# A change to a kernel

A Trainium2 kernel in raw Bass. Each change is traced through the code before it is run; then its result is given, and at the end why.

## The inputs

From the reference program:

~~~python
kernel_name = 'mk_gnn_resnorm_d1_gnn_r8_6eca3b'
~~~

The reference program's inputs, by name, type and shape:

~~~text
x: float32 [6250, 160]
src: int32 [100000]
dst: int32 [100000]
edge_attr_3: float32 [100000, 3]
edge_attr_64: float32 [100000, 64]
node_vec1: float32 [6250, 1]
L0_gnn_ln1_w0: float32 [64]
L0_gnn_ln1_b0: float32 [64]
L0_gnn_ln1_w1: float32 [32]
L0_gnn_ln2_w0: float32 [64]
L0_gnn_ln2_b0: float32 [64]
L0_gnn_ln2_w1: float32 [32]
L0_gnn_msrc_ws: float32 [64, 64]
L0_gnn_msrc_wv: float32 [32, 32]
L0_gnn_mdst_ws: float32 [64, 64]
L0_gnn_mdst_bs: float32 [64]
L0_gnn_mdst_wv: float32 [32, 32]
L0_gnn_rw1: float32 [64, 64]
L0_gnn_rb1: float32 [64]
L0_gnn_rg1: float32 [64]
L0_gnn_rbe1: float32 [64]
L0_gnn_rw2: float32 [64, 64]
L0_gnn_rb2: float32 [64]
L0_gnn_rg2: float32 [64]
L0_gnn_rbe2: float32 [64]
L0_gnn_rw3: float32 [64, 224]
L0_gnn_roff: float32 [224]
L0_gnn_lin_ws: float32 [96, 128]
L0_gnn_lin_bs: float32 [128]
L0_gnn_lin_wv: float32 [128, 32]
L0_gnn_alpha_dot: float32 [8, 8]
L0_gnn_proj_ws: float32 [64, 64]
L0_gnn_proj_bs: float32 [64]
L0_gnn_proj_wv: float32 [32, 32]
L0_gnn_f1_ws: float32 [64, 192]
L0_gnn_f1_bs: float32 [192]
L0_gnn_f1_wv: float32 [32, 64]
L0_gnn_f2_ws: float32 [128, 64]
L0_gnn_f2_bs: float32 [64]
L0_gnn_f2_wv: float32 [64, 32]
~~~

## The kernel

This version passes the check below. Parts that the changes do not touch are left out, as marked.

~~~python
import concourse.bass as bass
from concourse import mybir
from contextlib import ExitStack
F32 = mybir.dt.float32
BF16 = mybir.dt.bfloat16
I32 = mybir.dt.int32
ALU = mybir.AluOpType
ACT = mybir.ActivationFunctionType
AX = mybir.AxisListType
N, E = 6250, 100000
C0, C1 = 64, 32
CV = 3 * C1
C = C0 + CV
H = 8
M0, M1 = 128, 64
P = 125
G = 8
# ... lines 18 to 23 left out
SUMS = H + C
R_MAX, R_DST = SUMS, SUMS + H
BIG = 1e30
# ... lines 27 to 43 stand in the diff
    ap = ap.unsqueeze(axis)
    shape = list(ap.shape)
    shape[axis] = n
    return ap.broadcast_to(shape)
def build(nc, inp, out):
    ctx = ExitStack()
    with ctx:
        def sb(name, shape, dt=F32):
            return ctx.enter_context(nc.sbuf_tensor(name, shape, dt))
# ... lines 53 to 59 left out
        ones3 = sb("ones3", [3, 128], BF16)
        bias3 = sb("bias3", [3, B_END], BF16)
        ln1 = sb("ln1", [CV, 3])
        ln2 = sb("ln2", [CV, 3])
        mlp_affine = sb("mlp_affine", [128, 8])
        w_node_s = sb("w_node_s", [C0, 128])
# ... lines 66 to 75 stand in the diff
        w_f1_v = sb("w_f1_v", [CV, 192])
        w_f2_s = sb("w_f2_s", [M0, C0])
        w_f2_v = sb("w_f2_v", [CV, 2, CV])
        minus_half = sb("minus_half", [P, 16])
        idx_all = sb("idx_all", [P, GROUPS, 2 * G], I32)
        dst_all = sb("dst_all", [P, GROUPS, G])
# ... lines 82 to 85 left out
        area = sb("area", [128, AREA])
        top = [0]
        def part(parts, *dims, dt=F32, reset=False):
            if reset:
                top[0] = 0
            n = 1
            for d in dims:
                n *= d
            words = n if dt != BF16 else (n + 1) // 2
            ap = area[0:parts, top[0]:top[0] + words]
            top[0] += words
            assert top[0] <= AREA, top[0]
            if dt != F32:
                ap = ap.bitcast(dt)
            names = "abcd"[:len(dims)]
            if len(dims) > 1:
                ap = ap.rearrange(f"p ({' '.join(names)}) -> p {' '.join(names)}",
                                  **{m: d for m, d in zip(names[1:], dims[1:])})
            return ap
        K = TILES // 100
# ... lines 106 to 124 left out
        bias_row = part(1, B_END)
        bias_rest = part(1, B_END)
        bias_parts = part(1, 3, B_END, dt=BF16)
# ... lines 128 to 139 stand in the diff
        x_sum = part(P, NT)
        x_mean = part(P, NT)
# ... lines 142 to 174 left out
        dst_row = [part(P, G, P, dt=I32) for q in (0, 1)]
        dst_th = [part(G * H, P, dt=I32) for q in (0, 1)]
        idx = [part(P, 2 * G, dt=I32) for q in (0, 1)]
        dst_col = [part(P, G) for q in (0, 1)]
        rhat = [part(P, G, RDIR) for q in (0, 1)]
# ... lines 180 to 186 left out
        mlp_y = part(128, 4, P)
        h1_t = part(128, 4, P)
# ... lines 189 to 198 stand in the diff
        run_mask = part(G * H, P + 1)
        run_fwd = part(G * H, P)
# ... lines 201 to 209 stand in the diff
        last_max = part(100, K, HALF)
        chan = part(HALF, 2, TILES)
# ... lines 212 to 223 left out
        ps = [ctx.enter_context(nc.psum_tensor(f"ps{i}", [128, 512], F32)) for i in range(8)]
        PM = ps[0]
        PR, PW, PT, PL, PO = ps[1], ps[2], (ps[3], ps[4]), (ps[5], ps[6]), ps[7]
# ... lines 227 to 239 left out
        def W(name):
            return inp["L0_gnn_" + name]
        S = {}
        for name in (
            "zeroed", "weights_loaded", "weight_step", "bias_moved", "consts_made", "nat_loaded", "nat_cast",
            "cols_turned", "cols_kept", "vec_step", "vec_root", "search_step", "search_ready", "search_loaded",
            "x_loaded_0", "x_loaded_1", "norm_step", "x_var_ready", "x_rstd_ready", "x_norm_ready", "node_turned",
            "affine_ready", "node_projected", "table_ready", "stored_0", "stored_1",
# ... lines 248 to 254 stand in the diff
            "rows_ready", "rows_stored_0", "rows_stored_1",
            "last_loaded", "last_spread", "last_turned", "last_copied", "carry_step", "carry_exp_in", "carry_exp", "carry_done",
# ... lines 257 to 264 left out
        def done(h, q, lag, n, k, back=0):
            return h * (2 * n) + ((q - lag) * n + k + 1 - back)
        def turn(h, q, lag, n=16):
            return h * n + ((q - lag) // 2 + 1) * n
        def wait(eng, name, count):
            if isinstance(count, int) and count <= 0:
                return
            eng.wait_ge(S[name], count)
        def alone(eng, name, count):
            wait(eng, name, count)
            if not isinstance(count, int):
                eng.sem_inc(S["waits_passed"])
# ... lines 277 to 295 left out
            eng.drain().then_inc(S[name], 1)
            eng.wait_ge(S[name], 5)
# ... lines 298 to 304 stand in the diff
        def _(sp):
            def load(dst, src):
                sp.dma_start(dst, src, allow_slow_non_contiguous=True).then_inc(S["weights_loaded"], 16)
                loads[0] += 1
            def row(name):
                return W(name).unsqueeze(0)
# ... lines 311 to 315 left out
            for w, b, v, dst in (("ln1_w0", "ln1_b0", "ln1_w1", ln1), ("ln2_w0", "ln2_b0", "ln2_w1", ln2)):
                load(dst[0:C0, 0:1], W(w).unsqueeze(1))
                load(dst[0:C0, 1:2], W(b).unsqueeze(1))
                for d in range(3):
                    load(dst[C1 * d:C1 * (d + 1), 2:3], W(v).unsqueeze(1))
            load(w_node_s[:, 0:64], W("msrc_ws"))
            load(w_node_s[:, 64:128], W("mdst_ws"))
            for d in range(3):
# ... lines 324 to 331 stand in the diff
                         W("proj_wv").rearrange("(h k) n -> k h n", k=4)[k])
            for k in range(8):
                load(w_proj_s[8 * k:8 * k + 8, :], W("proj_ws").rearrange("(h k) n -> k h n", k=8)[k])
            for half in (0, 1):
                rows = slice(64 * half, 64 * half + 64)
                load(w_mlp[rows, 0, rows], W("rw1"))
                load(w_mlp[rows, 1, rows], W("rw2"))
                for c, v in enumerate(("rg1", "rbe1", "rg2", "rbe2")):
# ... lines 340 to 349 stand in the diff
                load(bias_row[:, B_MLP2 + 64 * t:B_MLP2 + 64 * t + 64], row("rb2"))
            for t in range(2):
                for at, lo, hi in W_ORDER:
                    load(bias_row[:, B_W + W_TILE * t + at:B_W + W_TILE * t + at + hi - lo], row("roff")[:, lo:hi])
            load(bias_row[:, B_PROJ:B_PROJ + 64], row("proj_bs"))
# ... lines 355 to 363 left out
            sp.wait_ge(S["weight_step"], WEIGHT_STEPS)
# ... lines 365 to 381 left out
            def step(h, q, live):
                if live(-1):
                    alone(sp, "es_turned", done(h, q, 1, 1, 0))
                    sp.dma_start(es_in[1 - q], es_v[h * 2 + (q + 1)]).then_inc(S[f"es_loaded_{1 - q}"], 16)
                if live(4):
                    alone(sp, "rows_ready", done(h, q, 4, G // 2, G // 2 - 1))
                    alone(sp, "max_kept", done(h, q, 4, 2, 1))
# ... lines 389 to 395 stand in the diff
                        S[f"meta_loaded_{1 - q}"], 16)
# ... lines 397 to 424 left out
        def _(pool):
# ... lines 426 to 490 left out
        def _(act):
            barrier(act, "prologue_over")
            def affine(u, w, count):
                wait(act, "node_turned" if w is ln1 else "tile_turned", count)
                nc.scalar.activation(tile_s[0:C0, u], PT[u][0:C0, 0:P], ACT.Identity, bias=w[0:C0, 1:2],
                                     scale=w[0:C0, 0:1]).then_inc(S["affine_ready" if w is ln1 else "tile_copied"], 1)
                nc.scalar.activation(tile_v[0:CV, u, 0], PT[u][0:CV, P:2 * P], ACT.Copy,
                                     scale=w[0:CV, 2:3]).then_inc(S["affine_ready" if w is ln1 else "tile_copied"], 1)
            def node_step(h, q, more):
                for t in range(NT):
                    u = (q * NT + t) % 2
                    wait(act, "node_projected", done(h, q, 0, NT, t, back=2))
# ... lines 503 to 506 left out
                    nc.scalar.copy(table[q][:, t], PL[u][0:P, 0:2 * C]).then_inc(S["table_ready"], 1)
            node_groups(act, node_step)
            barrier(act, "node_pass_over")
            def step(h, q, live):
                for j in range(G):
                    if live(0) and j == 0:
                        wait(act, "mlp_out", done(h, q, 1, 2, 0))
                        wait(act, "es_turned", done(h, q, 0, 1, 0))
                        nc.scalar.copy(es_t, PM[:, 0:4 * P].rearrange("p (a e) -> p a e", a=4)).then_inc(
                            S["es_copied"], 1)
                    if live(0) and j in (1, 4):
                        wait(act, "mlp_ss_ready", done(h, q, 0, 2, j // 4, back=1))
# ... lines 519 to 521 left out
                    if live(0) and j in (3, 6):
                        k = j // 6
                        wait(act, "mlp_h_ready", done(h, q, 0, 2, k, back=1))
                        wait(act, "mlp_turned", done(h, q, 0, 2, k))
                        turned = PM[:, 0:4 * P].rearrange("p (a e) -> p a e", a=4)
                        nc.scalar.activation(mlp_tanh, turned, ACT.Tanh, bias=mlp_affine[:, 5 + 2 * k:6 + 2 * k],
                                             scale=mlp_affine[:, 4 + 2 * k:5 + 2 * k]).then_inc(S["mlp_act_ready"], 1)
                        nc.scalar.activation(mlp_y, turned, ACT.Identity, bias=mlp_affine[:, 1 + 2 * k:2 + 2 * k],
                                             scale=mlp_affine[:, 2 * k:1 + 2 * k]).then_inc(S["mlp_act_ready"], 1)
                    lag, k = behind(j, LAG_SUM)
                    if live(lag) and k % 2 == 1:
# ... lines 533 to 535 left out
                        wait(act, "sums_ready", done(h, q, lag, G, k))
                        nc.scalar.copy(run_rows[r][:, k - 1:k + 1, 0:SUMS],
                                       PO[0:P, 0:2 * SUMS].rearrange("p (t c) -> p t c", t=2)).then_inc(
                            S["rows_ready"], 1)
                    lag, k = behind(j, LAG_T)
# ... lines 541 to 558 stand in the diff
            barrier(act, "edge_pass_over")
# ... lines 560 to 563 left out
            def last_pass(h, q, more):
                wait(act, "merge_in", done(h, q, 0, 1, 0))
                nc.scalar.activation(piece_e, piece_d, ACT.Exp).then_inc(S["merge_exp"], 1)
                for t in range(NT):
                    u = (q * NT + t) % 2
                    wait(act, "tile_turned", done(h, q, 0, 3 * NT, t))
                    wait(act, "projected", done(h, q, 0, NT, t, back=2) if t >= 2 else 0)
                    nc.scalar.copy(tile_s[0:C0, u], PT[u][0:C0, 0:P]).then_inc(S["tile_copied"], 1)
                    nc.scalar.copy(tile_v[0:CV, u, 0], PT[u][0:CV, P:2 * P]).then_inc(S["tile_copied"], 1)
                for t in range(NT):
                    u = (q * NT + t) % 2
                    wait(act, "f1_ready", done(h, q, 0, NT, t, back=2) if t >= 2 else 0)
                    affine(u, ln2, done(h, q, 0, 3 * NT, NT + t))
                    wait(act, "ff_scaled", done(h, q, 0, NT, t))
                    wait(act, "ff_ready", done(h, q, 0, 2 * NT, 2 * t + 1, back=4))
                    nc.scalar.activation(ff_t[:, u], ff_g[:, u, 0:192], ACT.Tanh, scale=0.5).then_inc(S["ff_tanh"], 1)
                for t in range(NT):
                    u = (q * NT + t) % 2
                    wait(act, "tile_turned", done(h, q, 0, 3 * NT, 2 * NT + t))
                    wait(act, "f2_ready", done(h, q, 0, NT, t, back=2) if t >= 2 else 0)
                    nc.scalar.copy(tile_s[:, u], PT[u][:, 0:P]).then_inc(S["tile_copied"], 1)
                    nc.scalar.copy(tile_v[0:CV, u], PT[u][0:CV, P:3 * P].rearrange("p (a e) -> p a e", a=2)).then_inc(
# ... lines 586 to 588 left out
        def _(pe):
            def mm(o, lhs_t, rhs, start=False, stop=False):
                return nc.tensor.matmul(o, lhs_t, rhs, start=start, stop=stop)
            def turn_tile(o, i, n):
                return nc.tensor.transpose(o, i, ident[0:n, 0:n])
            def bias(o, at, n, stop=False):
                return mm(o, ones3[:, 0:P], bias3[:, at:at + n], start=True, stop=stop)
            pe.wait_ge(S["consts_made"], 5)
            pe.wait_ge(S["nat_cast"], 2)
            for c in range(6):
                for b in range(4):
                    k = (c % 2) * 4 + b
                    nat = nat_f[:, c // 2, k] if c < 4 else spread(nat_f[:, 1, k, 0:1], 2, P)[:, 0, :]
                    turned = turn_tile(ps[c][0:P, 100 * b:100 * b + 100], nat, 100)
                turned.then_inc(S["cols_turned"], 1)
            pe.wait_ge(S["nat_loaded"], 48)
            for c in range(6):
# ... lines 606 to 608 left out
                for b in range(4):
                    turned = turn_tile(bank[0:P, 100 * b:100 * b + 100], nat_v[:, (c % 2) * 4 + b, :, c // 2], 100)
# ... lines 611 to 614 left out
            def node_step(h, q, more):
                for t in range(NT + 1):
# ... lines 617 to 622 left out
                    if t > 0:
                        u = (q * NT + t - 1) % 2
                        wait(pe, "affine_ready", done(h, q, 0, 2 * NT, 2 * t - 1))
                        wait(pe, "table_ready", done(h, q, 0, NT, t - 1, back=2))
# ... lines 627 to 631 left out
                        mm(o[:, C + C0:2 * C], tile_v[0:CV, u, 0], w_node_v[:, CV:2 * CV], stop=True).then_inc(
# ... lines 633 to 635 left out
            def mlp(h, q, k, j):
# ... lines 637 to 641 left out
                wait(pe, "mlp_n_ready", done(h, q, 0, 2, k, back=1))
# ... lines 643 to 646 left out
            def step(h, q, live):
                for j in range(G):
                    if live(0) and j == 0:
                        wait(pe, "mlp_act_ready", done(h, q, 1, 4, 3))
                        wait(pe, f"es_loaded_{q}", turn(h, q, 0))
                        for a in range(4):
                            turned = turn_tile(PM[:, P * a:P * a + P],
                                               es_in[q][:, 2 * a:2 * a + 2].rearrange("p t c -> p (t c)"), P)
                        turned.then_inc(S["es_turned"], 1)
# ... lines 656 to 659 left out
                    if live(0) and j in (3, 6):
# ... lines 661 to 666 left out
                        for a in range(4):
                            turned = turn_tile(PM[:, P * a:P * a + P],
                                               mlp_n[:, 2 * a:2 * a + 2].rearrange("p t c -> p (t c)"), P)
                        turned.then_inc(S["mlp_turned"], 1)
                    if live(1) and j % 2 == 0:
                        r = 1 - q
                        wait(pe, "prods_ready", done(h, q, 1, 2 * G, 2 * j - 1))
                        wait(pe, "mlp_h_ready", done(h, q, 1, 2, 1))
                        bias(PW[0:P, 0:2 * W_TILE], B_W, 2 * W_TILE)
                        last_mm = mm(PW[0:P, 0:2 * W_TILE], h2_t[r][:, j // 2], w3[:, :], stop=True)
                        last_mm.then_inc(S["w_ready"], 1)
# ... lines 678 to 703 stand in the diff
                        u = k % 2
# ... lines 705 to 717 stand in the diff
                    if live(2) and j == 5:
                        alone(pe, "max_ready", done(h, q, 2, 1, 0))
                        turn_tile(run_b, run_max, G * H).then_inc(S["max_turned"], 1)
# ... lines 721 to 724 left out
            for b in range(K // 4):
                for k in range(4):
                    cols = slice(100 * k, 100 * k + 100)
                    rows = last[:, 4 * b + k]
# ... lines 729 to 731 left out
                    turned = turn_tile(ps[6 + b][0:HALF, cols], spread(rows[:, R_DST:R_DST + 1], 2, HALF)[:, 0, :], 100)
                turned.then_inc(S["last_turned"], 1)
            pe.wait_ge(S["carry_done"], 1)
            for k in range(K):
                o = ps[k]
                col = scan_x.rearrange("p x (a k) -> p x k a", k=K)[:, :, k]
                turn_tile(o[0:100, 0:HALF], col[:, 0], HALF)
                turn_tile(o[0:100, HALF:SUMS], col[0:SUMS - HALF, 1], SUMS - HALF)
                turn_tile(o[0:100, R_MAX:R_MAX + H], scan_m[0:H].rearrange("p (a k) -> p k a", k=K)[:, k], H).then_inc(S["carry_turned"], 1)
            barrier(pe, "carry_over")
            def last_pass(h, q, more):
# ... lines 743 to 748 left out
                def turn_agg(t, u):
                    if t == 0:
                        wait(pe, "agg_ready", done(h, q, 0, 1, 0))
                    wait(pe, "tile_copied", done(h, q, 0, 6 * NT, 2 * t - 1, back=2))
                    turn_tile(PT[u][0:CV, P:2 * P], agg[:, t, H + C0:SUMS], P)
                    turn_tile(PT[u][0:C0, 0:P], agg[:, t, H:H + C0], P).then_inc(S["tile_turned"], 1)
                def project(t, u):
# ... lines 756 to 760 left out
                    mm(o[:, C0:C], tile_v[0:CV, u, 0], w_proj_v[:, :], stop=True).then_inc(S["projected"], 1)
                def turn_norm(t, u):
# ... lines 763 to 765 left out
                    wait(pe, "tile_copied", done(h, q, 0, 6 * NT, 2 * NT + 2 * t - 1, back=2))
                    turn_tile(PT[u][0:CV, P:2 * P], x_norm[0][:, t, C0:C], P)
                    turn_tile(PT[u][0:C0, 0:P], x_norm[0][:, t, 0:C0], P).then_inc(S["tile_turned"], 1)
# ... lines 769 to 799 left out
        def _(dve):
# ... lines 801 to 803 left out
                def link(ins):
                    count[0] += 1
                    ins.then_inc(S[name], 1)
                    dve.wait_ge(S[name], count[0])
# ... lines 808 to 816 left out
            for c in range(4):
                dve.wait_ge(S["cols_turned"], c + 1)
                at = c * 4
# ... lines 820 to 842 left out
            v.tensor_tensor(rh[:, :, 0:3], flat, spread(vec_inv, 2, 3), ALU.mult).then_inc(S["vec_step"], 1)
# ... lines 844 to 848 left out
            with dve.Fori(0, NODE_GROUPS) as i:
                links = [0]
                def search(ins):
                    links[0] += 1
                    ins.then_inc(S["search_step"], 1)
                    dve.wait_ge(S["search_step"], i * SEARCH_STEPS + links[0])
# ... lines 855 to 867 left out
            dve.wait_ge(S["weights_loaded"], 16 * LOADS)
# ... lines 869 to 877 left out
            link(v.tensor_scalar(w_f2_v[:, :, :], w_f2_v[:, :, :], 0.5, None, ALU.mult))
            link(v.tensor_scalar(mlp_affine[:, 4:8], mlp_affine[:, 0:4], 0.5, None, ALU.mult))
            mlp_bias = bias_row[:, B_MLP1:B_W].rearrange("p (l t c) -> p l t c", l=2, t=G)
            link(v.tensor_reduce(bias_mean, mlp_bias, AX.X, ALU.add))
# ... lines 882 to 900 stand in the diff
            link(v.tensor_tensor(bias_row, bias_rest, bias_parts[:, 1], ALU.subtract))
            link(v.tensor_copy(bias_parts[:, 2], bias_row))
# ... lines 903 to 920 left out
            def node_step(h, q, more):
                links = [0]
                def link(ins):
                    links[0] += 1
                    ins.then_inc(S["norm_step"], 1)
                    dve.wait_ge(S["norm_step"], h * (2 * NORM_STEPS) + (q * NORM_STEPS + links[0]))
# ... lines 927 to 930 left out
                assert links[0] == NORM_STEPS, links[0]
            node_groups(dve, node_step)
# ... lines 933 to 940 stand in the diff
                    p = j // 2
# ... lines 942 to 946 left out
                    if j == 0 and live(1):
# ... lines 948 to 953 stand in the diff
                    r = 1 - q
                    pair = slice(2 * p, 2 * p + 2)
                    mv = feat[:, :, C0:C]
                    if ea and j % 2 == 0:
                        if p == 0:
                            wait(dve, f"gathered_{r}", turn(h, q, 1, 16 * 2 * G))
                        wait(dve, "prods_ready", done(h, q, 1, 2 * G, 4 * p - 1))
                        wait(dve, "dots_in", done(h, q, 1, G // 2, p - 1))
# ... lines 962 to 974 stand in the diff
                            wait(dve, "rhat_ready", done(h, q, 1, 1, 0))
                        wait(dve, "sum_ready", done(h, q, 1, G // 2, p))
                        wait(dve, "dots_ready", done(h, q, 1, G // 2, p - 1))
# ... lines 978 to 1033 stand in the diff
                        wait(dve, "mlp_var_ready", done(h, q, 0, 2, k, back=1))
                        wait(dve, "mlp_squared", done(h, q, 0, 2, k))
                        v.tensor_reduce(mlp_ss, mlp_sq, AX.X, ALU.add).then_inc(S["mlp_ss_ready"], 1)
                        wait(dve, "mlp_rstd_ready", done(h, q, 0, 2, k, back=1))
# ... lines 1038 to 1040 left out
                    if live(0) and j in (2, 5):
                        k = j // 5
                        wait(dve, "mlp_turned", done(h, q, 0, 2, k, back=1))
# ... lines 1044 to 1046 left out
                    if live(0) and j in (3, 6):
# ... lines 1048 to 1051 left out
                        else:
                            wait(dve, "w_ready", done(h, q, 2, G // 2, G // 2 - 1))
# ... lines 1054 to 1060 stand in the diff
                        wait(dve, f"meta_loaded_{q}", turn(h, q, 2, 32))
                        v.tensor_tensor(run_ne[:, 0:P - 1], dst_th[q][:, 1:P], dst_th[q][:, 0:P - 1],
# ... lines 1063 to 1078 left out
                    if live(2) and j == 6:
                        wait(dve, "prob_ready", done(h, q, 3, 1, 0))
                        wait(dve, "max_turned", done(h, q, 2, 1, 0))
                        back = run_b.rearrange("p (t h) -> p t h", t=G)
                        v.tensor_tensor(logit_d, logit[q], back, ALU.subtract).then_inc(S["logit_d_ready"], 1)
                        wait(dve, f"rows_stored_{q}", turn(h, q, 4))
                        v.tensor_copy(run_rows[q][:, :, R_MAX:R_MAX + H], back).then_inc(S["max_kept"], 1)
                        wait(dve, "cols_ready", done(h, q, 2, 1, 0))
# ... lines 1087 to 1095 stand in the diff
            link = chain("carry_step")
            def by_tile(ap):
                return ap.rearrange("p (a k) -> p a k", k=K)
            dve.wait_ge(S["last_loaded"], 16)
            v.tensor_copy(last_max.rearrange("p t (k h) -> p t k h", h=H),
                          spread(last[:, :, R_MAX:R_MAX + H], 2, HALF // H)).then_inc(S["last_spread"], 1)
# ... lines 1102 to 1141 left out
            def last_pass(h, q, more):
                links = [0]
                def link(ins):
                    links[0] += 1
                    ins.then_inc(S["last_step"], 1)
                    dve.wait_ge(S["last_step"], h * (2 * LAST_STEPS) + (q * LAST_STEPS + links[0]))
# ... lines 1148 to 1234 left out
~~~

## The check

Each version is built for the chip and then run in the instruction-level simulator with its race detector on. The run must end, and the outputs must be finite and agree with the reference within bounds. A version can fail by a data race, a semaphore race, a deadlock, NaN or inf, wrong values, a read of memory that it has not written, or a refusal by the build. The simulator fills memory that was never written with NaN and refuses most reads of bytes that still belong to an earlier tile. The race detector takes semaphore waits and drains, with what follows from them, as order. Queue order serves between TensorE's matmuls and transposes, except in the row-tile case below; on another engine it does not order a compute instruction's write after an earlier compute instruction's read, whatever the distance. It also counts as data races, when nothing orders them, two engines on one PSUM bank and 32-partition quadrant, reads included; two matmuls from different row tiles of one tiling mode into one bank and quadrant; and two Pool instructions in which different Q7 cores both read or both write the same 16 partitions, the cores being counted from each operand's start partition. A wait on an engine's compute instruction covers its earlier compute instructions. Most reads of SBUF or PSUM bytes last written under another tensor's name are refused, padding included.

## Change 1, to the kernel above

~~~diff
--- before.py
+++ after.py
@@ -27,17 +27,25 @@
 EPS = 1e-5
 SQ3 = 3.0 ** 0.5
 SQ2 = 2.0 ** 0.5
-B_NODE, B_MLP1, B_MLP2, B_W, B_LIN, B_PROJ, B_F1, B_F2, B_END = 0, 320, 832, 1344, 1792, 2208, 2368, 2560, 2720
+B_NODE, B_MLP1, B_MLP2, B_W, B_PROJ, B_F1, B_F2, B_END = 0, 320, 832, 1344, 1792, 1952, 2144, 2304
 W_TILE = 224
-PROD = 352
-LIN = 416
+PROD = 4 * 128
+ONE, REST = C0 + C1, 128
+LIN = 328
+LIN_S = 200
 MSG = LIN - 64
-PAY = SUMS + 3 * CV
+PAY = SUMS + CV
 RDIR = 7
 LAG_T, LAG_LIN, LAG_ATT, LAG_PAY, LAG_SUM = 2, 3, 4, 16, 17
 W_ORDER = ((0, 0, 64), (64, 160, 192), (96, 64, 128), (160, 128, 160), (192, 192, 224))
 PIECES = 16 * 2 * NT
-LOADS, WEIGHT_STEPS, SEARCH_STEPS, NORM_STEPS, LAST_STEPS = 109, 31, 12, 9, 25
+LOADS, WEIGHT_STEPS, SEARCH_STEPS, NORM_STEPS, LAST_STEPS = 112, 31, 12, 9, 25
+REST_BLOCKS = ((0, 0, C0, CV, SQ3),) + tuple(
+    (C0 + C1 * b, lo, lo + C1, C1 * d, factor)
+    for b, (lo, d, factor) in enumerate(
+        [(C0, d, 1.0) for d in range(3)]
+        + [(C0 + C1, (d + 2) % 3, SQ3 / SQ2) for d in range(3)]
+        + [(C0 + C1, (d + 1) % 3, SQ3 / SQ2) for d in range(3)]))
 CARRY_ROWS = 2 + 8
 PEEL, LOOP_END, STEPS = 6, GROUPS - 2, GROUPS + 4
 def spread(ap, axis, n):
@@ -66,10 +74,8 @@
         w_node_v = sb("w_node_v", [CV, 192])
         w_mlp = sb("w_mlp", [128, 2, 128])
         w3 = sb("w3", [128, 2 * W_TILE])
-        w_lin = sb("w_lin", [CV, 192])
-        w_a = sb("w_a", [C0, C1])
-        w_b = sb("w_b", [CV, CV])
-        w_c = sb("w_c", [CV, CV])
+        w_lin = sb("w_lin", [128, LIN_S])
+        w_rest = sb("w_rest", [128, 3, 128])
         w_proj_s = sb("w_proj_s", [C0, C0])
         w_proj_v = sb("w_proj_v", [CV, CV])
         w_f1_s = sb("w_f1_s", [C0, 192])
@@ -128,12 +134,9 @@
         bias_mean = part(1, 2, G)
         mlp_mean = part(128, 2)
         w3_raw = part(128, 2 * W_TILE)
-        lin_raw = part(CV, 128)
-        adot = part(CV, 64)
-        linv_a = part(C0, C1)
-        linv_b = part(CV, CV)
-        linv_c = part(CV, CV)
-        lin_b_raw = part(1, 128)
+        lin_raw = part(CV + 1, 128)
+        adot = part(CV + 1, 64)
+        raw_rest = part(128, 3, C1)
         x_in = [part(P, NT, C, reset=(q == 0)) for q in (0, 1)]
         x_sq = part(P, NT, C)
         x_norm = [part(P, NT, C) for q in (0, 1)]
@@ -189,10 +192,11 @@
         h2_t = [part(128, 4, P) for q in (0, 1)]
         feat = part(P, 2, C + C1)
         dot_in = part(P, 2, CV)
+        prod_u = part(P, 2, CV)
         prod = [part(P, 2, PROD) for q in (0, 1)]
-        prod_t = [part(CV, 4, P) for q in (0, 1)]
-        att_tanh = [part(P, 64) for q in (0, 1)]
-        att_u = [part(P, 64) for q in (0, 1)]
+        prod_t = [part(128, 4, P) for q in (0, 1)]
+        att_tanh = [part(P, 2, 64) for q in (0, 1)]
+        att_u = part(P, 2, 64)
         msg = [part(P, G, MSG) for q in (0, 1)]
         logit = [part(P, G, H) for q in (0, 1)]
         run_ne = part(G * H, P)
@@ -201,9 +205,9 @@
         run_max = part(G * H, P)
         logit_d = part(P, G, H)
         prob = [part(P, G, H) for q in (0, 1)]
-        prob_r = [part(P, G, RDIR, H) for q in (0, 1)]
-        eq = [part(P, P) for q in (0, 1)]
-        pay = [part(P, PAY) for q in (0, 1)]
+        prob_r = [part(P, G, 3, H) for q in (0, 1)]
+        eq = [part(P, 2, P) for q in (0, 1)]
+        pay = [part(P, 2, PAY) for q in (0, 1)]
         run_rows = [part(P, G, ROW) for q in (0, 1)]
         HALF = 88
         last = part(100, K, ROW, reset=True)
@@ -248,7 +252,7 @@
             "es_loaded_0", "es_loaded_1", "meta_loaded_0", "meta_loaded_1", "gathered_0", "gathered_1",
             "idx_ready", "rhat_ready", "es_turned", "es_copied", "mlp_out", "mlp_squared", "mlp_ss_ready",
             "mlp_var_ready", "mlp_rstd_ready", "mlp_n_ready", "mlp_turned", "mlp_act_ready", "mlp_h_ready",
-            "edge_consts", "sum_ready", "dots_in", "dots_ready", "w_ready", "prods_ready", "prods_turned",
+            "edge_consts", "sum_ready", "dots_in", "dots_ready", "w_ready", "cross_in", "prods_ready", "prods_turned",
             "prods_copied", "lin_ready", "att_tanh_ready", "msg_ready", "att_u_ready", "logits_ready",
             "cols_ready", "run_ne_ready", "mask_ready", "logits_turned", "fwd_ready", "max_ready", "max_turned",
             "max_kept", "logit_d_ready", "prob_ready", "prob_r_ready", "eq_ready", "pay_ready", "sums_ready",
@@ -298,7 +302,7 @@
         def one(g):
             return bass.ds(g, 1)
         loads = [0]
-        ZERO_TILES = (w_mlp[:, :, :], w3_raw, w_node_v[:, :], linv_b, linv_c, w_proj_v[:, :], w_f1_v[:, :], w_f2_v[:, :, :], bias_row)
+        ZERO_TILES = (w_mlp[:, :, :], w3_raw, w_node_v[:, :], w_lin[:, :], w_rest[:, :, :], w_proj_v[:, :], w_f1_v[:, :], w_f2_v[:, :, :], bias_row)
         ZEROED = len(ZERO_TILES) + 1
         block = ctx.enter_context(nc.Block())
         @block.sync
@@ -324,8 +328,6 @@
                 rows = slice(C1 * d, C1 * (d + 1))
                 load(w_node_v[rows, C1 * d:C1 * (d + 1)], W("msrc_wv"))
                 load(w_node_v[rows, CV + C1 * d:CV + C1 * (d + 1)], W("mdst_wv"))
-                load(linv_b[rows, C1 * d:C1 * (d + 1)], W("lin_wv")[64:96, :])
-                load(linv_c[rows, C1 * d:C1 * (d + 1)], W("lin_wv")[96:128, :])
                 load(w_f1_v[rows, M1 * d:M1 * (d + 1)], W("f1_wv"))
                 for k in range(4):
                     load(w_proj_v[C1 * d + 8 * k:C1 * d + 8 * k + 8, C1 * d:C1 * (d + 1)],
@@ -340,10 +342,11 @@
                     load(mlp_affine[rows, c:c + 1], W(v).unsqueeze(1))
                 for at, lo, hi in W_ORDER:
                     load(w3_raw[rows, W_TILE * half + at:W_TILE * half + at + hi - lo], W("rw3")[:, lo:hi])
-            load(lin_raw, W("lin_ws"))
-            load(adot, W("alpha_dot").rearrange("(x h) k -> x (h k)", x=1).broadcast_to([CV, 64]))
-            load(linv_a, W("lin_wv")[0:64, :])
-            load(lin_b_raw, row("lin_bs"))
+            load(lin_raw[0:CV], W("lin_ws"))
+            load(adot, W("alpha_dot").rearrange("(x h) k -> x (h k)", x=1).broadcast_to([CV + 1, 64]))
+            for at, lo, hi, _, _ in REST_BLOCKS:
+                load(raw_rest[at % 128:at % 128 + hi - lo, at // 128], W("lin_wv")[lo:hi, :])
+            load(lin_raw[CV:CV + 1, :], row("lin_bs"))
             load(bias_row[:, B_NODE + C:B_NODE + C + 64], row("mdst_bs"))
             for t in range(G):
                 load(bias_row[:, B_MLP1 + 64 * t:B_MLP1 + 64 * t + 64], row("rb1"))
@@ -389,7 +392,7 @@
                     sp.dma_start(runs_v[h * 2 + (q - 4)], run_rows[q]).then_inc(S[f"rows_stored_{q}"], 16)
                 if live(1):
                     alone(sp, "run_ne_ready", done(h, q, 3, 1, 0))
-                    alone(sp, "eq_ready", done(h, q, 3, G, G - 1))
+                    alone(sp, "eq_ready", done(h, q, 3, G // 2, G // 2 - 1))
                     sp.dma_start(dst_row[1 - q], dst_row_v[h * 2 + (q - 1)].broadcast_to([P, G * P])
                                  .rearrange("p (t e) -> p t e", t=G)).then_inc(S[f"meta_loaded_{1 - q}"], 16)
                     sp.dma_start(dst_th[1 - q], dst_th_v[h * 2 + (q - 1)].broadcast_to([G, H, P])).then_inc(
@@ -541,18 +544,18 @@
                     if live(lag):
                         wait(act, "lin_ready", done(h, q, lag, G, k, back=2))
                         wait(act, "prods_turned", done(h, q, lag, G, k))
-                        nc.scalar.copy(prod_t[k % 2], PT[k % 2][0:CV, 0:4 * P].rearrange("p (a e) -> p a e", a=4)
+                        nc.scalar.copy(prod_t[k % 2], PT[k % 2][:, 0:4 * P].rearrange("p (a e) -> p a e", a=4)
                                        ).then_inc(S["prods_copied"], 1)
                     lag, k = behind(j, LAG_LIN)
                     if live(lag):
-                        wait(act, "att_u_ready", done(h, q, lag, G, k, back=2))
+                        wait(act, "att_u_ready", done(h, q, lag, G // 2, k // 2, back=2))
                         wait(act, "lin_ready", done(h, q, lag, G, k))
-                        nc.scalar.activation(att_tanh[k % 2], PL[k % 2][0:P, 0:64], ACT.Tanh, scale=0.5).then_inc(
+                        nc.scalar.activation(att_tanh[k // 2 % 2][:, k % 2], PL[k % 2][0:P, 0:64], ACT.Tanh, scale=0.5).then_inc(
                             S["att_tanh_ready"], 1)
-                        wait(act, "pay_ready", done(h, q, lag + 2, 5 * G, 5 * k + 4))
+                        wait(act, "pay_ready", done(h, q, lag + 2, G, 2 * (k // 2) + 1))
                         nc.scalar.copy(msg[(q - lag) % 2][:, k], PL[k % 2][0:P, 64:LIN]).then_inc(S["msg_ready"], 1)
                     if live(2) and j == 6:
-                        wait(act, "pay_ready", done(h, q, 4, 5 * G, 5 * G - 1))
+                        wait(act, "pay_ready", done(h, q, 4, G, G - 1))
                         wait(act, "logit_d_ready", done(h, q, 2, 1, 0))
                         nc.scalar.activation(prob[q], logit_d, ACT.Exp).then_inc(S["prob_ready"], 1)
             steps(act, step)
@@ -678,26 +681,22 @@
                     lag, k = behind(j, LAG_SUM)
                     if live(lag):
                         u = k % 2
-                        wait(pe, "eq_ready", done(h, q, lag, G, k))
-                        wait(pe, "pay_ready", done(h, q, lag, 5 * G, 5 * k + 4))
+                        r = k // 2 % 2
+                        wait(pe, "eq_ready", done(h, q, lag, G // 2, k // 2))
+                        wait(pe, "pay_ready", done(h, q, lag, G, 2 * (k // 2) + 1))
                         if u == 0:
                             wait(pe, "rows_ready", done(h, q, lag, G // 2, k // 2 - 1))
                         o = PO[0:P, SUMS * u:SUMS * (u + 1)]
-                        v = o[:, SUMS - CV:SUMS]
-                        a, plus, minus = (pay[u][:, SUMS + CV * n:SUMS + CV * (n + 1)] for n in range(3))
-                        mm(o, eq[u], pay[u][:, 0:SUMS], start=True)
-                        mm(v, eq[u], a)
-                        mm(v[:, 0:2 * C1], eq[u], plus[:, C1:CV])
-                        mm(v[:, 2 * C1:CV], eq[u], plus[:, 0:C1])
-                        mm(v[:, C1:CV], eq[u], minus[:, 0:2 * C1])
-                        mm(v[:, 0:C1], eq[u], minus[:, 2 * C1:CV], stop=True).then_inc(S["sums_ready"], 1)
+                        mm(o, eq[r][:, u], pay[r][:, u, 0:SUMS], start=True)
+                        mm(o[:, SUMS - CV:SUMS], eq[r][:, u], pay[r][:, u, SUMS:PAY], stop=True).then_inc(
+                            S["sums_ready"], 1)
                     lag, k = behind(j, LAG_T)
                     if live(lag):
                         wait(pe, "prods_ready", done(h, q, lag, 2 * G, 4 * (k // 2) + 3))
                         wait(pe, "prods_copied", done(h, q, lag, G, k, back=2))
-                        for a, lo in enumerate((0, 96, 160, 256)):
-                            turned = turn_tile(PT[k % 2][0:CV, P * a:P * a + P],
-                                               prod[(k // 2) % 2][:, k % 2, lo:lo + CV], P)
+                        for a in range(4):
+                            turned = turn_tile(PT[k % 2][:, P * a:P * a + P],
+                                               prod[(k // 2) % 2][:, k % 2, 128 * a:128 * a + 128], P)
                         turned.then_inc(S["prods_turned"], 1)
                     lag, k = behind(j, LAG_LIN)
                     if live(lag):
@@ -705,13 +704,12 @@
                         wait(pe, "prods_copied", done(h, q, lag, G, k))
                         wait(pe, "msg_ready", done(h, q, lag, G, k, back=2))
                         o = PL[u][0:P, :]
-                        bias(o[:, 0:LIN], B_LIN, LIN)
-                        mm(o[:, 0:192], prod_t[u][:, 0], w_lin[:, :])
-                        mm(o[:, 192:288], prod_t[u][:, 2], w_b[:, :])
-                        mm(o[:, 288:320], prod_t[u][0:C0, 1], w_a[:, :])
-                        mm(o[:, 320:416], prod_t[u][:, 3], w_c[:, :], stop=True).then_inc(S["lin_ready"], 1)
+                        mm(o[:, 0:LIN_S], prod_t[u][:, 0], w_lin[:, :], start=True)
+                        mm(o[:, LIN_S:LIN], prod_t[u][:, 1], w_rest[:, 0])
+                        mm(o[:, LIN_S:LIN], prod_t[u][:, 2], w_rest[:, 1])
+                        mm(o[:, LIN_S:LIN], prod_t[u][:, 3], w_rest[:, 2], stop=True).then_inc(S["lin_ready"], 1)
                     if live(2) and j == 4:
-                        wait(pe, "logits_ready", done(h, q, 2, G, G - 1))
+                        wait(pe, "logits_ready", done(h, q, 2, G // 2, G // 2 - 1))
                         wait(pe, "logit_d_ready", done(h, q, 3, 1, 0))
                         alone(pe, "max_kept", done(h, q, 3, 2, 1))
                         turn_tile(run_t, logit[q].rearrange("p t h -> p (t h)"), P).then_inc(S["logits_turned"], 1)
@@ -882,19 +880,16 @@
             link(v.tensor_scalar(bias_mean, bias_mean, 1.0 / 64, None, ALU.mult))
             for l in (0, 1):
                 link(v.tensor_tensor(mlp_bias[:, l], mlp_bias[:, l], spread(bias_mean[:, l], 2, 64), ALU.subtract))
-            lin_bias = bias_row[:, B_LIN:B_LIN + LIN]
-            for o, raw, dot in ((w_lin[:, :], lin_raw, adot), (lin_bias, lin_b_raw, adot[0:1, :])):
-                link(v.tensor_copy(o[:, 0:64], raw[:, 0:64]))
-                link(v.scalar_tensor_tensor(o[:, 64:128], raw[:, 0:64], 0.4, dot, ALU.mult, ALU.mult))
-                link(v.tensor_copy(o[:, 128:192].rearrange("p (k h) -> p k h", k=8),
-                                   raw[:, 64:128].rearrange("p (h k) -> p k h", h=H)))
-            link(v.tensor_scalar(w_a[:, :].rearrange("p (k h) -> p k h", k=4),
-                                 linv_a.rearrange("p (h k) -> p k h", h=H), SQ3, None, ALU.mult))
-            for o, raw, factor in ((w_b, linv_b, 1.0), (w_c, linv_c, SQ3 / SQ2)):
-                for d in range(3):
-                    link(v.tensor_scalar(o[:, C1 * d:C1 * (d + 1)].rearrange("p (k h) -> p k h", k=4),
-                                         raw[:, C1 * d:C1 * (d + 1)].rearrange("p (h k) -> p k h", h=H),
-                                         factor, None, ALU.mult))
+            link(v.tensor_copy(w_lin[0:CV + 1, 0:64], lin_raw[:, 0:64]))
+            link(v.scalar_tensor_tensor(w_lin[0:CV + 1, 64:128], lin_raw[:, 0:64], 0.4, adot, ALU.mult, ALU.mult))
+            link(v.memset(w_lin[ONE:ONE + 1, 128:128 + H], 1.0))
+            link(v.tensor_copy(w_lin[0:CV + 1, 128 + H:LIN_S].rearrange("p (k h) -> p k h", k=8),
+                               lin_raw[:, 64:128].rearrange("p (h k) -> p k h", h=H)))
+            for at, lo, hi, col, factor in REST_BLOCKS:
+                rows = slice(at % 128, at % 128 + hi - lo)
+                link(v.tensor_scalar(w_rest[rows, at // 128, col:col + C1].rearrange("p (k h) -> p k h", k=4),
+                                     raw_rest[rows, at // 128].rearrange("p (h k) -> p k h", h=H),
+                                     factor, None, ALU.mult))
             link(v.tensor_copy(bias_parts[:, 0], bias_row))
             link(v.tensor_tensor(bias_rest, bias_row, bias_parts[:, 0], ALU.subtract))
             link(v.tensor_copy(bias_parts[:, 1], bias_rest))
@@ -933,8 +928,13 @@
             barrier(dve, "node_pass_over")
             v.memset(run_mask, -BIG).then_inc(S["edge_consts"], 1)
             for q in (0, 1):
+                v.memset(prod[q], 0.0).then_inc(S["edge_consts"], 1)
+            for q in (0, 1):
                 v.memset(run_rows[q], 0.0).then_inc(S["edge_consts"], 1)
-            dve.wait_ge(S["edge_consts"], 3)
+            dve.wait_ge(S["edge_consts"], 5)
+            for q in (0, 1):
+                v.memset(prod[q][:, :, ONE:ONE + 1], 1.0).then_inc(S["edge_consts"], 1)
+            dve.wait_ge(S["edge_consts"], 7)
             v.tensor_copy(idx[0], idx_all[:, 0, :]).then_inc(S["idx_ready"], 1)
             def step(h, q, live):
                 for j in range(G):
@@ -948,6 +948,7 @@
                         r = 1 - q
                         wait(dve, "prob_r_ready", done(h, q, 3, 1, 0))
                         wait(dve, "dots_in", done(h, q, 3, G // 2, G // 2 - 1))
+                        wait(dve, "prods_ready", done(h, q, 3, 2 * G, 2 * G - 1))
                         v.tensor_copy(rhat[r], rhat_all[:, one(h * 2 + (q - 1))].rearrange(
                             "p x t c -> p (x t) c")).then_inc(S["rhat_ready"], 1)
                     ea = live(1)
@@ -962,13 +963,15 @@
                         v.tensor_tensor(feat[:, :, 0:C], got_s[r][:, pair], got_d[r][:, pair], ALU.add).then_inc(
                             S["sum_ready"], 1)
                     plag, pk = behind(j, LAG_PAY)
-                    pr, pu = (q - plag) % 2, pk % 2
-                    if live(plag):
+                    pr, pu = (q - plag) % 2, pk // 2 % 2
+                    paying = live(plag) and pk % 2 == 0
+                    pays = slice(pk, pk + 2)
+                    if paying:
                         if pk == 0:
                             wait(dve, f"meta_loaded_{pr}", turn(h, q, plag, 32))
                             wait(dve, "cols_ready", done(h, q, plag, 1, 0))
-                        wait(dve, "sums_ready", done(h, q, plag, G, pk, back=2))
-                        v.tensor_scalar(eq[pu], dst_row[pr][:, pk], dst_col[pr][:, pk:pk + 1], None,
+                        wait(dve, "sums_ready", done(h, q, plag, G, pk + 1, back=4))
+                        v.tensor_tensor(eq[pu], dst_row[pr][:, pays], spread(dst_col[pr][:, pays], 2, P),
                                         ALU.is_equal).then_inc(S["eq_ready"], 1)
                     if ea and j % 2 == 0:
                         if p == 0:
@@ -978,56 +981,62 @@
                         v.tensor_tensor(dot_in.rearrange("p t (d u) -> p t d u", d=3),
                                         mv.rearrange("p t (d u) -> p t d u", d=3),
                                         spread(rhat[r][:, pair, 0:3], 3, C1), ALU.mult).then_inc(S["dots_in"], 1)
-                    if live(plag):
-                        m = msg[pr][:, pk, 64:MSG]
+                    if paying:
                         if pk == 0:
                             wait(dve, "prob_r_ready", done(h, q, plag, 1, 0))
                             wait(dve, "prob_ready", done(h, q, plag, 1, 0))
-                        wait(dve, "msg_ready", done(h, q, plag, G, pk))
-                        v.tensor_tensor(pay[pu][:, H:SUMS].rearrange("p (k h) -> p k h", h=H),
-                                        m[:, 0:C].rearrange("p (k h) -> p k h", h=H),
-                                        spread(prob[pr][:, pk], 1, C // H), ALU.mult).then_inc(S["pay_ready"], 1)
-                        v.tensor_copy(pay[pu][:, 0:H], prob[pr][:, pk]).then_inc(S["pay_ready"], 1)
+                        wait(dve, "msg_ready", done(h, q, plag, G, pk + 1))
+                        v.tensor_tensor(pay[pu][:, :, 0:SUMS].rearrange("p t (k h) -> p t k h", h=H),
+                                        msg[pr][:, pays, 64:64 + SUMS].rearrange("p t (k h) -> p t k h", h=H),
+                                        spread(prob[pr][:, pays], 2, SUMS // H), ALU.mult).then_inc(S["pay_ready"], 1)
                     if ea and j % 2 == 0:
                         wait(dve, "dots_in", done(h, q, 1, G // 2, p))
                         v.tensor_reduce(feat[:, :, C:C + C1], dot_in.rearrange("p t (d u) -> p t u d", d=3), AX.X,
                                         ALU.add).then_inc(S["dots_ready"], 1)
+                    if paying:
+                        a = msg[pr][:, pays, 64 + SUMS:MSG].rearrange("p t (k h) -> p t k h", h=H)
+                        v.tensor_tensor(pay[pu][:, :, SUMS:PAY].rearrange("p t (d k h) -> p t d k h", d=3, h=H),
+                                        spread(a, 2, 3), spread(prob_r[pr][:, pays], 3, C1 // H),
+                                        ALU.mult).then_inc(S["pay_ready"], 1)
                     if ea and j % 2 == 1:
                         w = PW[0:P, 0:2 * W_TILE].rearrange("p (t c) -> p t c", t=2)
                         o = prod[p % 2]
+                        by_d = mv.rearrange("p t (d u) -> p t d u", d=3)
                         wait(dve, "dots_ready", done(h, q, 1, G // 2, p))
                         wait(dve, "prods_turned", done(h, q, 1, G, 2 * p + 1, back=4))
                         wait(dve, "w_ready", done(h, q, 1, G // 2, p))
-                        v.tensor_tensor(o[:, :, 0:192].rearrange("p t (a c) -> p t a c", a=2)[:, :, :, 0:C0],
-                                        w[:, :, 0:192].rearrange("p t (a c) -> p t a c", a=2)[:, :, :, 0:C0],
-                                        spread(feat[:, :, 0:C0], 2, 2), ALU.mult).then_inc(S["prods_ready"], 1)
-                        v.tensor_tensor(o[:, :, 64:96], w[:, :, 64:96], feat[:, :, C:C + C1], ALU.mult).then_inc(
+                        v.tensor_tensor(prod_u.rearrange("p t (d u) -> p t d u", d=3),
+                                        spread(w[:, :, 192:192 + C1], 2, 3), by_d, ALU.mult).then_inc(
+                            S["cross_in"], 1)
+                        v.tensor_tensor(
+                            o[:, :, 0:2 * REST].rearrange("p t (a c) -> p t a c", a=2)[:, :, :, 0:C0],
+                            w[:, :, 0:192].rearrange("p t (a c) -> p t a c", a=2)[:, :, :, 0:C0],
+                            spread(feat[:, :, 0:C0], 2, 2), ALU.mult).then_inc(S["prods_ready"], 1)
+                        v.tensor_tensor(o[:, :, C0:ONE], w[:, :, 64:96], feat[:, :, C:C + C1], ALU.mult).then_inc(
                             S["prods_ready"], 1)
-                        for at, lo in ((160, 160), (256, 192)):
-                            v.tensor_tensor(o[:, :, at:at + CV].rearrange("p t (d u) -> p t d u", d=3),
-                                            spread(w[:, :, lo:lo + C1], 2, 3),
-                                            mv.rearrange("p t (d u) -> p t d u", d=3), ALU.mult).then_inc(
-                                S["prods_ready"], 1)
+                        v.tensor_tensor(o[:, :, REST + C0:REST + C].rearrange("p t (d u) -> p t d u", d=3),
+                                        spread(w[:, :, 160:160 + C1], 2, 3), by_d, ALU.mult).then_inc(
+                            S["prods_ready"], 1)
+                        wait(dve, "cross_in", done(h, q, 1, G // 2, p))
+                        v.tensor_tensor(
+                            o[:, :, REST + C:REST + C + 2 * CV].rearrange("p t (x d u) -> p t x d u", x=2, d=3),
+                            spread(prod_u.rearrange("p t (d u) -> p t d u", d=3), 2, 2),
+                            spread(rhat[r][:, pair, 1:7].rearrange("p t (x d) -> p t x d", x=2), 4, C1),
+                            ALU.mult).then_inc(S["prods_ready"], 1)
                     lag, k = behind(j, LAG_ATT)
-                    if live(lag):
-                        wait(dve, "logits_ready", done(h, q, lag, G, k, back=2))
+                    if live(lag) and k % 2 == 1:
+                        wait(dve, "logits_ready", done(h, q, lag, G // 2, k // 2, back=1))
                         wait(dve, "att_tanh_ready", done(h, q, lag, G, k))
                         wait(dve, "msg_ready", done(h, q, lag, G, k))
-                        v.scalar_tensor_tensor(att_u[k % 2], att_tanh[k % 2], 1.5, msg[(q - lag) % 2][:, k, 0:64],
+                        v.scalar_tensor_tensor(att_u, att_tanh[k // 2 % 2], 1.5,
+                                               msg[(q - lag) % 2][:, k - 1:k + 1, 0:64],
                                                ALU.add, ALU.mult).then_inc(S["att_u_ready"], 1)
-                    if live(plag):
-                        a = m[:, C:C + C1].rearrange("p (k h) -> p k h", h=H)
-                        c_ = m[:, C + C1:C + C1 + CV].rearrange("p (d k h) -> p d k h", d=3, h=H)
-                        for n, (src_, lo) in enumerate(((spread(a, 1, 3), 0), (c_, 1), (c_, 4))):
-                            v.tensor_tensor(
-                                pay[pu][:, SUMS + CV * n:SUMS + CV * (n + 1)].rearrange("p (d k h) -> p d k h", d=3, h=H),
-                                src_, spread(prob_r[pr][:, pk, lo:lo + 3], 2, 4), ALU.mult).then_inc(S["pay_ready"], 1)
-                    if live(lag):
-                        wait(dve, "att_u_ready", done(h, q, lag, G, k))
-                        if k == 0:
+                        wait(dve, "att_u_ready", done(h, q, lag, G // 2, k // 2))
+                        if k == 1:
                             wait(dve, "logit_d_ready", done(h, q, lag + 2, 1, 0))
                             wait(dve, "logits_turned", done(h, q, lag + 2, 1, 0))
-                        v.tensor_reduce(logit[(q - lag) % 2][:, k], att_u[k % 2].rearrange("p (h k) -> p h k", h=H),
+                        v.tensor_reduce(logit[(q - lag) % 2][:, k - 1:k + 1],
+                                        att_u.rearrange("p t (h k) -> p t h k", h=H),
                                         AX.X, ALU.add).then_inc(S["logits_ready"], 1)
                     if live(0) and j in (1, 4):
                         k = j // 4
@@ -1054,7 +1063,7 @@
                         v.scalar_tensor_tensor((h1_t, h2_t[q])[k], mlp_tanh, 1.0, mlp_y, ALU.add, ALU.mult).then_inc(
                             S["mlp_h_ready"], 1)
                     if live(2) and j == 3:
-                        wait(dve, "eq_ready", done(h, q, 4, G, G - 1))
+                        wait(dve, "eq_ready", done(h, q, 4, G // 2, G // 2 - 1))
                         v.tensor_copy(dst_col[q], dst_all[:, one(h * 2 + (q - 2))].rearrange("p x t -> p (x t)")
                                       ).then_inc(S["cols_ready"], 1)
                         wait(dve, "mask_ready", done(h, q, 3, 1, 0))
@@ -1087,9 +1096,9 @@
                         v.tensor_copy(run_rows[q][:, :, R_DST:R_DST + 1], dst_col[q].unsqueeze(2)).then_inc(
                             S["max_kept"], 1)
                     if live(2) and j == 7:
-                        wait(dve, "pay_ready", done(h, q, 4, 5 * G, 5 * G - 1))
+                        wait(dve, "pay_ready", done(h, q, 4, G, G - 1))
                         wait(dve, "prob_ready", done(h, q, 2, 1, 0))
-                        v.tensor_tensor(prob_r[q], spread(prob[q], 2, RDIR), spread(rhat[q], 3, H), ALU.mult).then_inc(
+                        v.tensor_tensor(prob_r[q], spread(prob[q], 2, 3), spread(rhat[q][:, :, 0:3], 3, H), ALU.mult).then_inc(
                             S["prob_r_ready"], 1)
             steps(dve, step)
             barrier(dve, "edge_pass_over")
~~~

### Trace

1. The diff, in order.
- Constants: B_LIN is dropped. PROD is 512, LIN 328, LIN_S 200, MSG 264 and PAY SUMS+96. LOADS goes from 109 to 112 and WEIGHT_STEPS stays 31. REST_BLOCKS is new.
- Tensors: w_lin becomes [128,200]. w_rest [128,3,128] replaces w_a, w_b and w_c.
- Parts: lin_raw and adot change, and raw_rest and prod_u are added.
- Semaphore: cross_in is added.
- The zero list; then SP: loads, and the eq_ready count.
- ACT: copy over 128 partitions, tanh into pairs, pay_ready counts.
- PE: two sums matmuls, four 128-wide transposes, four lin matmuls without a bias matmul.
- DVE: weight links, edge_consts up to 7, paired eq, pay, att_u and logits, cross products, three-wide prob_r.

2. Loads. The removed ones are linv_b and linv_c in a loop of three (6) and linv_a (1). The added ones are one per REST block. REST_BLOCKS has 1 + 3 + 3 + 3 = 10 entries. 109 - 7 + 10 = 112, which matches LOADS. ZERO_TILES loses two tiles and gains two, so ZEROED is unchanged.

3. Weight links get the same count. The old block had 3 links for each of two outputs (6), one for w_a, and 2 x 3 for w_b and w_c, so 13. The new block has copy, scalar_tensor_tensor, memset and copy (4), then one per REST block (10), so 14. No other line in this hunk adds or removes a link, so weight_step ends one higher than before.

4. Is 31 still the right total? `sp.wait_ge(S["weight_step"], WEIGHT_STEPS)` passed before, so at least 31 increments existed. There are now at least 32. Each link waits on the running count, so the DVE itself stays ordered. If 31 was the exact old total, SP now passes when the last link has not completed. Nothing in the diff moves the constant, although LOADS on the same line was moved.

5. What would that last link be? The final printed links are `bias_rest` minus `bias_parts[:, 1]` into `bias_row`, then `link(v.tensor_copy(bias_parts[:, 2], bias_row))`. bias3 is a [3, B_END] tensor and a semaphore bias_moved exists, so the three parts must reach three partitions. A DMA after SP's weight_step wait fits that. Those SP lines (365 to 381) and DVE lines 903 to 920 are left out. If the copy is step 32, the DMA reading bias_parts begins after step 31 with nothing ordering it behind step 32's write. DMA queues give no order against a DVE write; only the semaphore does.

6. REST layout. Blocks start at 0 (64 rows), then 64, 96, ..., 320, ending at 352. No block crosses a multiple of 128, and the starts modulo 128 are 0, 32, 64 and 96. prod columns 128:480 hold 64 + 96 + 192 in that order. Columns 480:512 are zeroed by memset and meet zero rows of w_rest. Columns 97:128 are zero too, and ONE = 96 is 1.0, matching bias row CV = 96 of w_lin. This closes.

7. Cross mapping. The old plus product with rhat 1:4 sent d=1,2 to v 0,1 and d=0 to v 2, that is (d+2)%3. The old minus sent d to (d+1)%3. REST_BLOCKS uses the same columns with the same SQ3/SQ2. The operand rhat[1:7] split as (x d) gives the same factors. The values agree.

8. lin output. w_lin columns are 0:64, 64:128, 128:136 (ones) and 136:200. The rest occupies 200:328. In msg, offset 64:232 is H + 64 + 96 = SUMS, and 232:264 is the 32-wide a block. prob times one gives the R-sum columns. In PSUM the first matmul has start=True and clears the bank's bits; columns 200:328 then overwrite on their first write and accumulate twice more, as the Trainium skill's PSUM page describes. 328 columns fit one bank.

9. Sums. pay writes 0:SUMS and SUMS:PAY for both tiles; PE reads both after pay_ready at index 2*(k//2)+1. For k = 0 and 1 that waits for count 2, and for k = 7 count 8, equal to G increments per step. eq_ready has 4 per step. The eq[pu] rewrite at pk = 4 waits for sums at index 5 - 4 = 1, covering tiles 0 and 1, its previous readers. This closes.

10. Attention pairs. att_u has one buffer. The write for pair p waits for logits_ready with back=1, the reduce of pair p-1. att_tanh slot k//2%2 is rewritten after att_u_ready two pairs back. msg rewriting waits for pay_ready of the pair. This closes.

11. prod_u. It is written under `cross_in` and read by the fourth prods instruction after `wait(dve, "cross_in", ...)`. For p = 1 the rewrite follows the even-j wait prods_ready index 3, so the earlier read is complete. It reads PW before the prods increments on which PE waits. rhat[r] is reloaded only after the new prods_ready wait. This closes.

12. First reads and legality. The prod memsets are complete at edge_consts 5 before the ONE memsets, and all are waited at 7. PT is written on 128 partitions by 128-wide transposes before ACT copies them. Among the five-axis operands, the prod output merges to (t, 192), prod_u to (t, x, 96), rhat to (t, 6, 32), and prob_r to (6, 4, 8). Each has three free dimensions. Each instruction has at most one PSUM input. Area use falls on balance, since msg loses 16 x 88 words.

13. The pair rewrite holds on every count, so the weak place is weight_step: one more link against an unchanged 31. The ranking is a race between the bias_parts[:, 2] copy and the DMA first, then an assertion in the left-out lines if one compares the count. If the left-out lines place unrelated links after the bias copy, the early wait could be harmless and the version would pass. The forecast is a data race in the prologue.

Verdict before the run: it fails with a data race (chance of passing: 30 in 100).

### Result

The version failed with a data race.

~~~text
RaceCondition: Single-core race (core 0)
READ(area) without proper synchronization with prior op WRITE(area) which is DVE instruction #196, but this READ is only synchronized with DVE instructions through #195. The current op is SDMA packets on HWDGE queue of SP (qSPDynamicHW) engines 0,1,2,3,4,5,6,7,8,9,10,11,12,13,14,15 (#117 on engine 0).
Prior Instruction I-6679 : DVE TensorCopy wait:S[weight_step]>=31 out=[dt.bfloat16@area_set+46484:[[68000, 1], [1, 2304]]] in=[dt.float32@area_set+16330:[[34000, 1], [1, 2304]]]  update:S[weight_step]++1
Current Instruction I-171 :  SP DMACopy out=[dt.bfloat16@bias3_set+4608:[[2304, 1], [144, 16], [1, 144]]] in=[dt.bfloat16@area_set+46484:[[68000, 1], [144, 16], [1, 144]]] queue=qSPDynamicHW mode=Copy oob_is_err=True cce_op=AluOpType.bypass single_packet=False ant_dge_precooked=False  update:S[bias_moved]+=16
~~~

## Trying a fix

Steps 3 to 5 found it: DVE instruction #196 is the `bias_parts[:, 2]` copy, itself waiting for weight_step 31 and so raising it to 32, while SP's DMA into bias3 is ordered only through #195. `WEIGHT_STEPS` must count the fourteenth new link.

~~~diff
--- before.py
+++ after.py
@@ -40,5 +40,5 @@
 W_ORDER = ((0, 0, 64), (64, 160, 192), (96, 64, 128), (160, 128, 160), (192, 192, 224))
 PIECES = 16 * 2 * NT
-LOADS, WEIGHT_STEPS, SEARCH_STEPS, NORM_STEPS, LAST_STEPS = 112, 31, 12, 9, 25
+LOADS, WEIGHT_STEPS, SEARCH_STEPS, NORM_STEPS, LAST_STEPS = 112, 32, 12, 9, 25
 REST_BLOCKS = ((0, 0, C0, CV, SQ3),) + tuple(
     (C0 + C1 * b, lo, lo + C1, C1 * d, factor)
~~~

With 32, `sp.wait_ge(S["weight_step"], WEIGHT_STEPS)` covers the copy into `bias_parts[:, 2]`, so the DMAs into bias3 read all three parts after their writes. The copy's own wait for 31 shows that its increment makes 32, so the count is reachable. The remaining risk is a later fault in the paired edge pass, which the early stop may have hidden; the trace's checks of it found none. Chance of passing: 83 in 100.

The patched version passed the check.

The pass confirms that 32 is a reachable count and that no second fault lay behind the first in this check; the patched version was not run on a chip. The patch cures the fault: SP's wait now takes in the copy that its DMA reads. The change stays whole. No other printed constant needs mending.

## Why change 1 failed

The rule is the code's counting and the checker's: a wait covers the steps counted up to its value, and nothing after them. Before the change, 13 links stood where 14 stand now, so the same 31 took in the last copy.

A chip would be exposed too. The Trainium skill says the engines synchronize only through semaphores, and DMA waits happen on the issuing sequencer. The third part could be loaded stale; whether timing would hide that is not run.

The trace in hindsight. The forecast was right, and steps 3 to 5 decided it. One slip stands in step 12, which says that each merged operand has three free dimensions; the prod output that it gives as (t, 192) has two, and nothing turned on it. Step 5 inferred the DMA from left-out SP lines, and it also left open whether the copy is step 32; the message settles both. The doubts in step 13, an assertion on the count or unrelated links after the copy, did not decide the run. The pass of the patched version at 32 bears out the closings of steps 6 to 12 in the simulator only.

To carry over. When a change replaces instructions in a chain counted by one semaphore, recount the increments up to the last write that another queue needs, and compare that count with the constant that the queue waits for. A constant that is too low lets the queue read before that write has completed.
